# A change to a kernel

A Trainium2 kernel in raw Bass for eight cores. Each change is traced through the code before it is run; then its result is given, and at the end why.

## The inputs

The reference program's inputs, by name, type and shape, before any split over the cores:

~~~text
L0_attn_hidden_states: float32 [2, 512, 512]
L0_attn_w_qa: float32 [512, 192]
L0_attn_g_qa: float32 [192]
L0_attn_w_qb: float32 [192, 6144]
L0_attn_w_kva: float32 [512, 128]
L0_attn_g_kva: float32 [64]
L0_attn_w_kvb: float32 [64, 8192]
L0_attn_w_o: float32 [4096, 512]
L0_ffn_lora_A: float32 [8, 16, 512]
L0_ffn_lora_B: float32 [8, 512, 16]
L0_ffn_W: float32 [512, 512]
L0_ffn_bias: float32 [512]
L0_ffn_lora_weights: float32 [8]
L0_c: float32 [2, 512]
L0_wmod: float32 [512, 3072]
~~~

## The kernel

This version passes the check below. Parts that the changes do not touch are left out, as marked.

~~~python
from contextlib import ExitStack
import numpy as np
import concourse.bass as bass
from concourse import mybir
CORES = 8
B, S, H = 2, 512, 512
NH = 32
QR, KVR, RD, ND, VD = 192, 64, 64, 128, 128
P = 128
KT = S // P
HC = H // P
QRB = QR - P
LAT = QR + KVR + RD
WQ_COLS = QR + KVR
GH = 4
G = NH // GH
SECTIONS = 6
SCALING = (ND + RD) ** -0.5
EPS_LN, EPS_RMS = 1e-5, 1e-6
SHIFT_A, SCALE_A, GATE_A, SHIFT_B, SCALE_B, GATE_B = range(SECTIONS)
WARM_UP = 16
KEEP_WARM = 3
KEEP_WARM_EARLY = 4
KEEP_WARM_LATE = 5
PIECES = (slice(0, H // 2), slice(H // 2, 3 * H // 4), slice(3 * H // 4, H))
T_LAG = 3
WO_LAG = 7
O_LAG = 10
PROBS = 6
RAW_WQ = 3
WO_RING = 6
W_RING = 4
EARLY_ABSORB = 4
ABSORBED_IN = {3: 4, 5: 5, 11: 6, 15: 7}
GATE_A_AT, GATE_B_AT = 6, 19
GATE_STEPS = (7, 10, 14), (20, 22, 27)
SUM_AT = {GATE_A: 0, SHIFT_B: 1, GATE_B: 2, SCALE_B: 0}
SUMMED_IN = {GATE_A: (-2, -1, 0, 0), SHIFT_B: (10, 11, 11, 12), GATE_B: (15, 15, 18, 18), SCALE_B: (23, 26, 30, 31)}
def build(nc, x, c_col, w_lat, g_lat_q, g_lat_k, wq_pack, rope_pack, wv_pack, wo_pack, w_mod,
          lora_a, lora_b, lora_w, w_ffn, bias, ident_in, rope_q, rope_k, out):
    fp32 = mybir.dt.float32
    f32r = mybir.dt.float32r
    ALU = mybir.AluOpType
    ACT = mybir.ActivationFunctionType
    AX_X = mybir.AxisListType.X
    ctx = ExitStack()
    with ctx:
        def sb(name, shape, dt=fp32, where=ctx):
            return where.enter_context(nc.sbuf_tensor(name, shape, dt))
        def sem(name):
            return ctx.enter_context(nc.semaphore(name))
        ident = sb("ident", [P, P])
        x_own = sb("x_own", [P, H])
        ropeq = sb("ropeq", [P, 2, RD])
        ropek = sb("ropek", [P, 2, KT, RD])
        gq = sb("gq", [P, 2])
        gk = sb("gk", [P, KVR])
        bias_b = sb("bias_b", [P, H])
        c_in = sb("c_in", [P, HC])
        e_col = sb("e_col", [P, HC])
        s_col = sb("s_col", [P, HC])
        ones = sb("ones", [P, P])
        mod_col = sb("mod_col", [P, 4, HC])
        stats = sb("stats", [P, KT, 6])
        mv = sb("mv", [P, KT, 2])
# ... lines 66 to 71 left out
        mod_sum = sb("mod_sum", [P, 3, H])
        gates = sb("gates", [P, 2, H])
        kt_hi = sb("kt_hi", [P, S], f32r)
        kt_lo = sb("kt_lo", [P, S], f32r)
# ... lines 76 to 119 left out
        lora_b_sb = sb("lora_b_sb", [P, H])
        lora_w_sb = sb("lora_w_sb", [P, 1])
        w_ffn_sb = sb("w_ffn_sb", [P, HC, H])
        lora_h = sb("lora_h", [P, P])
        late = ExitStack()
        x2 = sb("x2", [P, H], where=late)
# ... lines 126 to 130 left out
        ps = [ctx.enter_context(nc.psum_tensor(f"ps{i}", [P, S], fp32)) for i in range(8)]
        s_bank, t_bank, pv_bank, q_bank, v_bank, o_bank = ps[0:2], ps[2:4], ps[4], ps[5], ps[6], ps[7]
        turn_bank, q_lat_bank, mod_bank = ps[0:4], ps[4], ps[5]
        kv_bank, kt_bank = (ps[6], ps[2]), ps[0:2]
        ld_c, ld_ident, ld_lat_q, ld_lat_k, ld_rope, ld_gain, ld_bias, ld_lora, ld_ffn, stored = (
            sem(n) for n in ("ld_c", "ld_ident", "ld_lat_q", "ld_lat_k", "ld_rope", "ld_gain", "ld_bias", "ld_lora", "ld_ffn",
                             "stored"))
        ld_x = [sem(f"ld_x{t}") for t in range(KT)]
        ld_mod = [[sem(f"ld_mod{s}_{k}") for k in range(HC)] for s in range(SECTIONS)]
        ld_wq, ld_rw, ld_wvo = ([sem(f"{n}{g}") for g in range(G)] for n in ("ld_wq", "ld_rw", "ld_wvo"))
        dve_step, pool_step = sem("dve_step"), sem("pool_step")
        ones_ready, e_ready, silu_ready, shift_ready, var_ready, sd_ready, xn_act, xn_dve, turned, mod_done, mod_ready = (
            sem(n) for n in ("ones_ready", "e_ready", "silu_ready", "shift_ready", "var_ready", "sd_ready", "xn_act", "xn_dve",
                             "turned", "mod_done", "mod_ready"))
        own_modulated, rest_act, rest_dve = (sem(n) for n in ("own_modulated", "rest_act", "rest_dve"))
        q_lat_done, kv_done, q_squared, k_squared, q_nrm, k_nrm, q_tok_ready, kp_ready, kc_ready = (
            sem(n) for n in ("q_lat_done", "kv_done", "q_squared", "k_squared", "q_nrm", "k_nrm",
                             "q_tok_ready", "kp_ready", "kc_ready"))
        scale_act, scale_added = sem("scale_act"), sem("scale_added")
        scale_summed, k_rope_copied, k_roped = (sem(n) for n in ("scale_summed", "k_rope_copied", "k_roped"))
        q_lat_turned, k_turned, qlat_hi, qlat_lo, kt_hi_ready, kt_lo_ready = (
            sem(n) for n in ("q_lat_turned", "k_turned", "qlat_hi", "qlat_lo", "kt_hi_ready", "kt_lo_ready"))
        absorbed, w_hi_ready, w_lo_ready, rope_hi_ready, rope_lo_ready = (
            sem(n) for n in ("absorbed", "w_hi_ready", "w_lo_ready", "rope_hi_ready", "rope_lo_ready"))
        q_done, q_copied, q_roped, qt_done, q_hi_ready, q_lo_ready = (
            sem(n) for n in ("q_done", "q_copied", "q_roped", "qt_done", "q_hi_ready", "q_lo_ready"))
        s_done, max_ready, exp_done, rec_ready, normed, normed_dve, t_done, t_hi_ready, t_lo_ready = (
            sem(n) for n in ("s_done", "max_ready", "exp_done", "rec_ready", "normed", "normed_dve", "t_done", "t_hi_ready",
                             "t_lo_ready"))
        pv_done, x_ready, v_done, v_hi_ready, v_lo_ready, wo_hi_ready, wo_lo_ready, o_done = (
            sem(n) for n in ("pv_done", "x_ready", "v_done", "v_hi_ready", "v_lo_ready", "wo_hi_ready", "wo_lo_ready",
                             "o_done"))
        chunk_summed = sem("chunk_summed")
        mod2_ready = sem("mod2_ready")
        o_half, w_ffn_gated = sem("o_half"), sem("w_ffn_gated")
        wo_lo_dve, gate_size = sem("wo_lo_dve"), sem("gate_size")
        pv_half, mod_summed, mod_used, extra_copied, gate_abs, gate_ready, lora_b_ready = (
            sem(n) for n in ("pv_half", "mod_summed", "mod_used", "extra_copied", "gate_abs", "gate_ready",
                             "lora_b_ready"))
        x2_ready, var2_ready, sd2_ready, xn2_ready, turned2, h2_act, h2_dve, lora_done, lora_ready, xb_ready = (
            sem(n) for n in ("x2_ready", "var2_ready", "sd2_ready", "xn2_ready", "turned2", "h2_act", "h2_dve",
                             "lora_done", "lora_ready", "xb_ready"))
        ffn_done, y_ready = sem("ffn_done"), sem("y_ready")
        block = ctx.enter_context(nc.Block())
        def slots():
            return range(NH)
        def tokens(t):
            return x_own[:, :] if t == 0 else x_rest[:, t - 1, :]
        def group_in(g):
            return g if 0 <= g < G else None
        def absorb_bank(g):
            return (o_bank, t_bank[1], o_bank, v_bank)[g] if g < EARLY_ABSORB else v_bank
        def key_half(k):
            tiles = slice(2 * k, 2 * k + 2)
            return tiles, slice(2 * k * P, 2 * (k + 1) * P), kv_bank[k][:, 0:2 * P].rearrange("p (t d) -> p t d", d=P)
        def copied_before(i):
            return 2 if GATE_B_AT < i else 0
        def on_vector(i):
            return i >= WO_LAG and i % GH == GH - 1
        def split_on_vector(m):
            return m in (NH - 5, NH - 3, NH - 1)
        def wo_split_by(m):
            before = sum(split_on_vector(n) for n in range(m + 1))
            return (wo_lo_dve, before) if split_on_vector(m) else (wo_lo_ready, m + 1 - before)
        def ffn_bank(k):
            return (t_bank[1], pv_bank, v_bank)[k][:, 0:PIECES[k].stop - PIECES[k].start]
        def queries_by(g):
            return g + 2 if g >= 0 else 0
        def query_part(g, half):
            heads = slice(2 * half, 2 * half + 2) if g == 0 else slice(0, GH)
            return (half + 1 if g == 0 else queries_by(g), heads, slice(heads.start * P, heads.stop * P),
                    q_lat_bank if g == 0 and half else q_bank)
        def values_of(g):
            return v_hi[:, g % 2, :], v_lo[:, g % 2, :]
        def normed_by(i):
            before = sum(on_vector(n) for n in range(i + 1))
            return (normed_dve, before) if on_vector(i) else (normed, i + 1 - before)
        def wait_count(eng, semaphore, count):
            if count > 0:
                eng.wait_ge(semaphore, count)
        @block.sync
        def _(sp):
            def load_wq(g):
                if g >= RAW_WQ:
                    sp.wait_ge(absorbed, g - RAW_WQ + 1)
                    sp.wait_ge(rope_lo_ready, 2 * (g - RAW_WQ + 1))
                sp.dma_start(wq_in[:, g % RAW_WQ], wq_pack[g]).then_inc(ld_wq[g], 16)
                sp.dma_start(rope_in[:, g % RAW_WQ], rope_pack[g]).then_inc(ld_rw[g], 16)
            def load_wo(g):
                if g >= 2:
                    sp.wait_ge(v_done, g - 1)
                    sp.wait_ge(wo_lo_ready, GH * (g - 1))
                sp.dma_start(wv_in[:, g % 2], wv_pack[g]).then_inc(ld_wvo[g], 16)
                sp.dma_start(wo_in[:, g % 2], wo_pack[g]).then_inc(ld_wvo[g], 16)
            def load_mod(section, sections_before):
                wait_count(sp, mod_summed, sections_before)
                for k in range(HC):
                    sp.dma_start(wm[:, k, :], w_mod[section, :, k, :]).then_inc(ld_mod[section][k], 16)
            sp.dma_start(c_in[:, :], c_col).then_inc(ld_c, 16)
            sp.dma_start(x_own[:, :], x[0:P, :]).then_inc(ld_x[0], 16)
            sp.dma_start(ident[:, :], ident_in).then_inc(ld_ident, 16)
            for place, section in enumerate((SCALE_A, SHIFT_A)):
                for k in range(HC):
                    sp.dma_start(wm_a[:, place, k, :], w_mod[section, :, k, :]).then_inc(ld_mod[section][k], 16)
            for t in range(1, KT):
                sp.dma_start(x_rest[:, t - 1, :], x[t * P:(t + 1) * P, :]).then_inc(ld_x[t], 16)
            sp.dma_start(w_l[:, :, 0:QR], w_lat[:, :, 0:QR]).then_inc(ld_lat_q, 16)
            sp.dma_start(w_l[:, :, QR:LAT], w_lat[:, :, QR:LAT]).then_inc(ld_lat_k, 16)
            load_wq(0)
            sp.dma_start(gq[:, :], g_lat_q).then_inc(ld_gain, 16)
            sp.dma_start(gk[:, :], g_lat_k.partition_broadcast(P)).then_inc(ld_gain, 16)
            sp.dma_start(ropek[:, :, :, :], rope_k).then_inc(ld_rope, 16)
            sp.dma_start(ropeq[:, :, :], rope_q).then_inc(ld_rope, 16)
            load_mod(GATE_A, 0)
            for g in range(1, RAW_WQ):
                load_wq(g)
            load_wq(3)
            load_wo(0)
            load_wq(4)
            load_wo(1)
            for g in range(5, G):
                load_wq(g)
            for g in range(2, G):
                if g <= 4:
                    load_mod((SHIFT_B, GATE_B, SCALE_B)[g - 2], g + 1)
                load_wo(g)
                if g == 5:
                    sp.dma_start(bias_b[:, :], bias.partition_broadcast(P)).then_inc(ld_bias, 16)
                    sp.dma_start(lora_a_sb[:, :, :], lora_a).then_inc(ld_lora, 16)
                    sp.dma_start(lora_b_sb[:, :], lora_b).then_inc(ld_lora, 16)
                    sp.dma_start(lora_w_sb[:, :], lora_w).then_inc(ld_lora, 16)
                    sp.dma_start(w_ffn_sb[:, :, :], w_ffn).then_inc(ld_ffn, 16)
            for k, cols in enumerate(PIECES):
                sp.wait_ge(y_ready, k + 1)
                sp.dma_start(out[:, cols], y[:, cols]).then_inc(stored, 16)
            sp.wait_ge(stored, 16 * len(PIECES))
        @block.tensor
        def _(pe):
            mm = nc.tensor.matmul
            turn = nc.tensor.transpose
            def mod_columns(bank, col, place):
                for n in range(HC):
                    last = mm(bank[:, col + n:col + n + 1], mod_sum[:, place, n * P:(n + 1) * P], ones[:, 0:1],
                              start=True, stop=True)
                return last
            def mod_rows(bank, place):
                return mm(bank[:, :], ones[:, :], mod_sum[:, place, :], start=True, stop=True)
            def absorb(g):
                pe.wait_ge(ld_wq[g], 16)
                bank = absorb_bank(g)
                for h in range(GH):
                    w_k = wq_in[:, g % RAW_WQ, h, QR:WQ_COLS]
                    mm(bank[:, h * P:h * P + KVR], wq_in[:, g % RAW_WQ, h, 0:P], w_k, start=True, stop=True)
                    last = mm(bank[0:QRB, h * P + KVR:(h + 1) * P], wq_in[:, g % RAW_WQ, h, P:QR], w_k,
                              start=True, stop=True)
                last.then_inc(absorbed, 1)
            def query(g, half=0):
# ... lines 288 to 295 left out
                else:
                    pe.wait_ge(q_lo_ready, queries_by(g - 1))
                hi_a = wh[:, g % W_RING, 0, heads].rearrange("p h d -> p (h d)")
                lo_a = wl[:, g % W_RING, heads].rearrange("p h d -> p (h d)")
# ... lines 300 to 306 left out
            def turn_query(g, half=0):
                count, heads, _, bank = query_part(g, half)
                pe.wait_ge(q_roped, count)
                for h in range(heads.start, heads.stop):
                    last = turn(bank[:, h * P:(h + 1) * P], qs[:, h, :], ident[:, :])
                last.then_inc(qt_done, 1)
            def keep_warm(count, bank=o_bank):
                for _ in range(count):
                    mm(bank[:, 0:P], ones[:, :], ones[:, :], start=True, stop=True)
            def key_latents(t):
                for c in range(HC):
                    last = mm(kv_bank[t // 2][:, t % 2 * P:(t % 2 + 1) * P], h_t[:, c, t * P:(t + 1) * P], w_l[:, c, QR:LAT],
                              start=(c == 0), stop=(c == HC - 1))
                if t % 2:
                    last.then_inc(kv_done, 1)
            def turn_keys(k):
                pe.wait_ge(kp_ready, k + 1)
                pe.wait_ge(k_roped, k + 1)
                for t in range(2):
                    last = turn(kt_bank[k][:, t * P:(t + 1) * P], kp[:, 2 * k + t, :], ident[:, :])
                last.then_inc(k_turned, 1)
# ... lines 328 to 330 left out
            def turn_tokens(t):
                pe.wait_ge(xn_act if t < 2 else xn_dve, t + 1 if t < 2 else t - 1)
                for c in range(HC):
                    last = turn(turn_bank[c][:, t * P:(t + 1) * P], xn[:, t, c * P:(c + 1) * P], ident[:, :])
                last.then_inc(turned, 1)
# ... lines 336 to 346 left out
            keep_warm(KEEP_WARM)
            pe.wait_ge(mod_summed, 2)
            mod_columns(mod_bank, HC, 1).then_inc(mod_done, 1)
            keep_warm(KEEP_WARM)
            pe.wait_ge(ld_lat_q, 16)
# ... lines 352 to 375 left out
            def scores(i):
# ... lines 377 to 379 left out
                if new_queries:
                    pe.wait_ge(q_hi_ready, count)
                if i == 0:
                    pe.wait_ge(kt_lo_ready, 1)
# ... lines 384 to 387 left out
                if new_queries:
                    pe.wait_ge(q_lo_ready, count)
                mm(bank[:, :], q_lo[:, g % 2, cols], kt_hi[:, :], start=False, stop=False)
                if i == 0:
                    pe.wait_ge(kt_lo_ready, 2)
                mm(bank[:, :], q_hi[:, g % 2, cols], kt_lo[:, :], start=False, stop=True).then_inc(s_done, 1)
            def turn_probs(i):
                pe.wait_ge(*normed_by(i))
                if i == 1:
                    pe.wait_ge(w_lo_ready, 2 * 2)
                wait_count(pe, t_lo_ready, i - 1)
                for j in range(KT):
                    last = turn(t_bank[i % 2][:, j * P:(j + 1) * P], probs[:, i % PROBS, j * P:(j + 1) * P], ident[:, :])
                last.then_inc(t_done, 1)
            def weigh_latents(g, part):
                if part is pt_hi:
                    pe.wait_ge(t_hi_ready, GH * (g + 1))
                    if g == 0:
                        pe.wait_ge(kc_ready, 2)
                    wait_count(pe, x_ready, g)
                else:
                    pe.wait_ge(t_lo_ready, GH * (g + 1))
                for j in range(KT):
                    last = mm(pv_bank[:, :], kc[:, j, :], part[:, g % 2, j].rearrange("p h q -> p (h q)"),
                              start=(part is pt_hi and j == 0), stop=(part is pt_lo and j == KT - 1))
                last.then_inc(pv_half if part is pt_hi else pv_done, 1)
            def values(g):
                pe.wait_ge(ld_wvo[g], 32)
                pe.wait_ge(x_ready, g + 1)
                wait_count(pe, v_lo_ready, g)
                wait_count(pe, w_lo_ready, 2 * min(G, EARLY_ABSORB + g + 2))
                wait_count(pe, extra_copied, copied_before(GH * (g + 2) + 1))
                for h in range(GH):
                    cols = slice(h * P, (h + 1) * P)
                    last = mm(v_bank[:, cols], wv_in[:, g % 2, h, :], x_sb[:, cols], start=True, stop=True)
                last.then_inc(v_done, 1)
            def project(m):
                g, h = divmod(m, GH)
                if h == 0:
                    pe.wait_ge(v_hi_ready, g + 1)
                    pe.wait_ge(v_lo_ready, g + 1)
                if m == 0:
                    pe.wait_ge(extra_copied, 1)
                pe.wait_ge(*wo_split_by(m))
                cols, r = slice(h * P, (h + 1) * P), m % WO_RING
                hi, lo = values_of(g)
                mm(o_bank[:, :], lo[:, cols], wo_hi[:, r, :], start=(m == 0), stop=False)
                mm(o_bank[:, :], hi[:, cols], wo_lo[:, r, :], start=False, stop=False)
                mm(o_bank[:, :], hi[:, cols], wo_hi[:, r, :], start=False, stop=(m == NH - GH - 1)).then_inc(o_done, 1)
            def project_last_group():
                hi, lo = values_of(G - 1)
                pe.wait_ge(v_hi_ready, G)
                pe.wait_ge(v_lo_ready, G)
                for k in range(2):
                    pe.wait_ge(exp_done, NH)
                    half = slice(k * H // 2, (k + 1) * H // 2)
                    for h in range(GH):
                        m = NH - GH + h
                        pe.wait_ge(*wo_split_by(m))
                        cols, r = slice(h * P, (h + 1) * P), m % WO_RING
                        bank = s_bank[k][:, 0:H // 2]
                        mm(bank, lo[:, cols], wo_hi[:, r, half], start=(h == 0), stop=False)
                        mm(bank, hi[:, cols], wo_lo[:, r, half], start=False, stop=False)
                        last = mm(bank, hi[:, cols], wo_hi[:, r, half], start=False, stop=(h == GH - 1))
                    last.then_inc(o_half, 1)
            for i in slots():
                g, r = divmod(i, GH)
# ... lines 455 to 457 left out
                if i + 2 in (2, 3):
                    pe.wait_ge(w_lo_ready, 2 * (i + 1))
                    absorb(i + 2)
                if r == 0 and group_in(g + 1):
                    query(g + 1)
                if r == 1 and group_in(g - 2) is not None:
                    values(g - 2)
                if r < 2 and i >= O_LAG:
                    project(i - O_LAG)
                if r == 2 and group_in(g + 1):
                    turn_query(g + 1)
                if r == 2 and i >= O_LAG:
                    project(i - O_LAG)
                if r >= 2 and group_in(g - 1) is not None:
                    weigh_latents(g - 1, (pt_hi, pt_lo)[r - 2])
                if r == 3 and i >= O_LAG:
                    project(i - O_LAG)
                if i in ABSORBED_IN:
                    wait_count(pe, v_lo_ready, g - 1)
                    wait_count(pe, w_lo_ready, 2 * ABSORBED_IN[i])
                    absorb(ABSORBED_IN[i])
                if i == GATE_A_AT:
                    pe.wait_ge(mod_summed, 3)
                    mod_rows(o_bank, SUM_AT[GATE_A]).then_inc(mod_used, 1)
                if i == GATE_B_AT:
                    pe.wait_ge(v_lo_ready, g - 1)
                    pe.wait_ge(w_lo_ready, 2 * G)
                    pe.wait_ge(mod_summed, 5)
                    mod_rows(v_bank, SUM_AT[GATE_B]).then_inc(mod_used, 1)
            first_left = NH - O_LAG
            turn_probs(NH - 3)
            project(first_left)
            turn_probs(NH - 2)
            project(first_left + 1)
            turn_probs(NH - 1)
            values(G - 2)
            weigh_latents(G - 1, pt_hi)
            weigh_latents(G - 1, pt_lo)
            project(first_left + 2)
            values(G - 1)
            for m in range(first_left + 3, NH - GH):
                project(m)
            project_last_group()
            pe.wait_ge(v_lo_ready, G)
            pe.wait_ge(mod_summed, 6)
            mod_columns(v_bank, 0, SUM_AT[SCALE_B])
            mod_columns(v_bank, HC, SUM_AT[SHIFT_B]).then_inc(mod_used, 1)
            keep_warm(KEEP_WARM_LATE, q_bank)
            for c in range(HC):
                pe.wait_ge(xn2_ready, c // 2 + 1)
                last = turn(s_bank[c // 2][:, c % 2 * P:(c % 2 + 1) * P], xn2[:, c * P:(c + 1) * P], ident[:, :])
                if c % 2:
                    last.then_inc(turned2, 1)
            keep_warm(KEEP_WARM - 1, q_bank)
            pe.wait_ge(ld_lora, 48)
            for c in range(HC):
                pe.wait_ge(h2_dve if c < 2 else h2_act, c % 2 + 1)
                last = mm(t_bank[0][:, 0:P], lora_a_sb[:, c, :], h2[:, c, :], start=(c == 0), stop=(c == HC - 1))
            last.then_inc(lora_done, 1)
            for k, cols in enumerate(PIECES):
                bank = ffn_bank(k)
                for c in range(HC):
                    if k == 0:
                        pe.wait_ge(w_ffn_gated, c + 1)
                    mm(bank, h2[:, c, :], w_ffn_sb[:, c, cols], start=(c == 0), stop=False)
                if k == 0:
                    pe.wait_ge(lora_ready, 1)
                    pe.wait_ge(lora_b_ready, 2)
                mm(bank, lora_h[:, :], lora_b_sb[:, cols], start=False, stop=True).then_inc(ffn_done, 1)
        @block.vector
        def _(dve):
            v = nc.vector
            chain = [0]
            def link(ins):
                chain[0] += 1
                ins.then_inc(dve_step, 1)
                dve.wait_ge(dve_step, chain[0])
            dve.wait_ge(ones_ready, 2)
            dve.wait_ge(e_ready, 1)
            link(v.tensor_scalar(e_col[:, :], e_col[:, :], 1.0, None, ALU.add))
            link(v.reciprocal(e_col[:, :], e_col[:, :]))
            v.tensor_tensor(s_col[:, :], c_in[:, :], e_col[:, :], ALU.mult).then_inc(silu_ready, 1)
            def sum_chunk(place, rows, k, cols=slice(0, H)):
                total = mod_sum[:, place, cols]
                if k == 0:
                    return v.tensor_scalar(total, rows, s_col[:, 0:1], None, ALU.mult)
                return v.scalar_tensor_tensor(total, rows, s_col[:, k:k + 1], total, ALU.mult, ALU.add)
            def norm_tokens(n):
                tiles = (range(1), range(1, KT))[n]
                for t in tiles:
                    dve.wait_ge(ld_x[t], 16)
                    last = v.bn_stats(stats[:, t, :], tokens(t))
                link(last)
                for t in tiles:
                    last = v.bn_aggr(mv[:, t, :], stats[:, t, :])
                last.then_inc(var_ready, 1)
            def norm_scales(n):
                part = (slice(0, 1), slice(1, KT))[n]
                dve.wait_ge(var_ready, n + 1)
                dve.wait_ge(sd_ready, n + 1)
                link(v.reciprocal(rs[:, part], sd[:, part]))
                v.scalar_tensor_tensor(shift[:, part], mv[:, part, 0], -1.0, rs[:, part], ALU.mult,
                                       ALU.mult).then_inc(shift_ready, 1)
# ... lines 561 to 584 left out
            def absorbed_low(g):
                dve.wait_ge(w_hi_ready, 2 * (g + 1))
                bank = absorb_bank(g)
                parts = bank[:, :].rearrange("p (h a d) -> p a h d", a=2, d=KVR)
                v.tensor_tensor(wl[:, g % W_RING, :, 0:KVR], parts[:, 0], wh[:, g % W_RING, 0, :, 0:KVR].bitcast(fp32),
                                ALU.subtract).then_inc(w_lo_ready, 1)
                v.tensor_tensor(wh[QRB:P, g % W_RING, 1, :, 0:KVR], parts[0:QRB, 1],
                                wh[0:QRB, g % W_RING, 1, :, 0:KVR].bitcast(fp32), ALU.subtract).then_inc(w_lo_ready, 1)
            def rope_query(g, which=0):
                count, heads, _, _ = query_part(g, which)
                dve.wait_ge(q_copied, count)
                def by_head(table):
                    return table.unsqueeze(1).broadcast_to((P, heads.stop - heads.start, table.shape[1]))
                half = RD // 2
                v.tensor_tensor(q_cos[:, heads, :], qs[:, heads, KVR:P], by_head(ropeq[:, 0, :]), ALU.mult)
                v.tensor_tensor(q_sin[:, heads, 0:half], qs[:, heads, KVR + half:P], by_head(ropeq[:, 1, 0:half]),
                                ALU.mult)
                link(v.tensor_tensor(q_sin[:, heads, half:RD], qs[:, heads, KVR:KVR + half],
                                     by_head(ropeq[:, 1, half:RD]), ALU.mult))
                v.tensor_tensor(qs[:, heads, KVR:P], q_cos[:, heads, :], q_sin[:, heads, :], ALU.add).then_inc(q_roped, 1)
            def query_low(g, half=0):
                count, _, cols, bank = query_part(g, half)
                dve.wait_ge(q_hi_ready, count)
                v.tensor_tensor(q_lo[:, g % 2, cols], bank[:, cols], q_hi[:, g % 2, cols].bitcast(fp32),
                                ALU.subtract).then_inc(q_lo_ready, 1)
            def sum_sections(i):
                for n, (section, summed_in) in enumerate(SUMMED_IN.items()):
                    for k in range(HC):
                        if summed_in[k] != i:
                            continue
                        dve.wait_ge(ld_mod[section][k], 16)
                        if k == 0 and section == SCALE_B:
                            dve.wait_ge(gate_ready, 1)
                        if k > 0:
                            dve.wait_ge(chunk_summed, (HC - 1) * n + k)
                        sum_chunk(SUM_AT[section], wm[:, k, :], k).then_inc(chunk_summed if k < HC - 1 else mod_summed, 1)
            dve.wait_ge(q_nrm, 1)
            link(v.tensor_scalar(nrm[:, 0:1], nrm[:, 0:1], QR ** -0.5 / SCALING, EPS_RMS / SCALING, ALU.mult, ALU.add))
# ... lines 623 to 628 left out
            for c in range(2):
                v.tensor_scalar(h_t[:, c, P:S], turn_bank[c][:, P:S], mod_col[:, 0, c:c + 1],
                                mod_col[:, 1, c:c + 1], ALU.mult, ALU.add).then_inc(rest_dve, 1)
            dve.wait_ge(mod_done, 1)
            sum_sections(-2)
# ... lines 634 to 638 left out
            def norm_keys(k):
                tiles, _, lat = key_half(k)
                sums = slice(1 + 2 * k, 3 + 2 * k)
                dve.wait_ge(k_nrm, k + 1)
                link(v.tensor_scalar(nrm[:, sums], nrm[:, sums], KVR ** -0.5, EPS_RMS, ALU.mult, ALU.add))
                link(v.reciprocal(rms[:, sums], nrm[:, sums]))
                for t in range(2):
                    last = v.scalar_tensor_tensor(kp[:, 2 * k + t, 0:KVR], lat[:, t, 0:KVR],
                                                  rms[:, 1 + 2 * k + t:2 + 2 * k + t], gk[:, :], ALU.mult, ALU.mult)
                last.then_inc(kp_ready, 1)
            def keys_low(k):
                _, keys, _ = key_half(k)
                dve.wait_ge(kt_hi_ready, k + 1)
                v.tensor_tensor(kt_lo[:, keys], kt_bank[k][:, 0:2 * P], kt_hi[:, keys].bitcast(fp32),
                                ALU.subtract).then_inc(kt_lo_ready, 1)
# ... lines 654 to 663 left out
            def finish_gate(kind, step):
# ... lines 665 to 671 left out
                else:
                    dve.wait_ge(extra_copied, kind + 1)
                    dve.wait_ge(gate_size, kind + 1)
                    v.scalar_tensor_tensor(gate, gate, -1.0, size, ALU.add, ALU.mult).then_inc(gate_ready, 1)
            def finish_gates(i, steps):
                for kind in range(2):
                    for step in steps:
                        if GATE_STEPS[kind][step] == i:
                            finish_gate(kind, step)
            def normalise(i):
                b = i % PROBS
                dve.wait_ge(exp_done, i + 1)
                v.reciprocal(row_rec[:, b:b + 1], row_sum[:, b:b + 1]).then_inc(rec_ready, 1)
                if on_vector(i):
                    dve.wait_ge(rec_ready, i + 1)
                    v.tensor_scalar(probs[:, b, :], probs[:, b, :], row_rec[:, b:b + 1], None,
                                    ALU.mult).then_inc(normed_dve, 1)
            def probs_low(i):
                g, h = divmod(i, GH)
                dve.wait_ge(t_hi_ready, i + 1)
                v.tensor_tensor(pt_lo[:, g % 2, :, h, :], t_bank[i % 2][:, :].rearrange("p (j q) -> p j q", q=P),
                                pt_hi[:, g % 2, :, h, :].bitcast(fp32), ALU.subtract).then_inc(t_lo_ready, 1)
            def values_low(g):
                hi, lo = values_of(g)
                dve.wait_ge(v_hi_ready, g + 1)
                v.tensor_tensor(lo, v_bank[:, :], hi.bitcast(fp32), ALU.subtract).then_inc(v_lo_ready, 1)
            def wo_low(m):
                dve.wait_ge(wo_hi_ready, m + 1)
                v.tensor_tensor(wo_lo[:, m % WO_RING, :], wo_in[:, m // GH % 2, m % GH, :],
                                wo_hi[:, m % WO_RING, :].bitcast(fp32), ALU.subtract).then_inc(wo_lo_dve, 1)
# ... lines 702 to 731 left out
            dve.wait_ge(ld_lora, 48)
            v.tensor_scalar(lora_b_sb[:, :], lora_b_sb[:, :], lora_w_sb[:, 0:1], 2.0, ALU.mult,
                            ALU.mult).then_inc(lora_b_ready, 1)
            values_low(G - 1)
            wo_low(NH - 1)
            dve.wait_ge(gate_ready, 1)
            dve.wait_ge(o_done, NH - GH)
            link(v.tensor_tensor(x2[:, :], o_bank[:, :], gates[:, 0, :], ALU.mult))
            link(v.tensor_tensor(x2[:, :], x2[:, :], x_own[:, :], ALU.add))
            halves = [slice(k * H // 2, (k + 1) * H // 2) for k in range(2)]
            for k, cols in enumerate(halves):
                dve.wait_ge(o_half, k + 1)
                v.tensor_tensor(y[:, cols], s_bank[k][:, 0:H // 2], gates[:, 0, cols], ALU.mult).then_inc(dve_step, 1)
                chain[0] += 1
                if k == 1:
                    dve.wait_ge(x2_ready, 1)
                    v.bn_stats(stats[:, 0, :], x2[:, halves[0]])
                dve.wait_ge(dve_step, chain[0])
                v.tensor_tensor(x2[:, cols], x2[:, cols], y[:, cols], ALU.add).then_inc(x2_ready, 1)
            dve.wait_ge(x2_ready, 2)
            link(v.bn_stats(stats[:, 1, :], x2[:, halves[1]]))
            v.bn_aggr(mv[:, 0, :], stats[:, 0:2, :].rearrange("p k s -> p (k s)")).then_inc(var2_ready, 1)
            dve.wait_ge(sd2_ready, 1)
            link(v.reciprocal(rs[:, 0:1], sd[:, 0:1]))
            for k in range(2):
                cols = slice(k * H // 2, (k + 1) * H // 2)
                v.tensor_scalar(xn2[:, cols], x2[:, cols], mv[:, 0, 0:1], rs[:, 0:1], ALU.subtract,
                                ALU.mult).then_inc(xn2_ready, 1)
            dve.wait_ge(turned2, 1)
            dve.wait_ge(mod2_ready, 2)
            for c in range(2):
                v.tensor_scalar(h2[:, c, :], s_bank[0][:, c * P:(c + 1) * P], mod_col[:, 2, c:c + 1],
                                mod_col[:, 3, c:c + 1], ALU.mult, ALU.add).then_inc(h2_dve, 1)
            dve.wait_ge(gate_ready, 2)
            dve.wait_ge(lora_b_ready, 1)
            v.tensor_tensor(lora_b_sb[:, :], lora_b_sb[:, :], gates[:, 1, :], ALU.mult).then_inc(lora_b_ready, 1)
            dve.wait_ge(xb_ready, 1)
            for k, cols in enumerate(PIECES):
                dve.wait_ge(ffn_done, k + 1)
                v.tensor_tensor(y[:, cols], ffn_bank(k), x2[:, cols], ALU.add).then_inc(y_ready, 1)
        @block.scalar
        def _(act):
            a = nc.scalar
            act.wait_ge(ld_c, 16)
            a.activation(e_col[:, :], c_in[:, :], ACT.Exp, scale=-1.0).then_inc(e_ready, 1)
            def deviations(n):
                part = (slice(0, 1), slice(1, KT))[n]
                act.wait_ge(var_ready, n + 1)
                a.activation(sd[:, part], mv[:, part, 1], ACT.Sqrt, bias=eps_ln[:, :]).then_inc(sd_ready, 1)
            def norm_tile(n):
                act.wait_ge(shift_ready, n + 1)
                a.activation(xn[:, n, :], tokens(n), ACT.Identity, scale=rs[:, n:n + 1],
                             bias=shift[:, n:n + 1]).then_inc(xn_act, 1)
            def modulate(chunks, cols, done):
                for c in chunks:
                    a.activation(h_t[:, c, cols], turn_bank[c][:, cols], ACT.Identity, scale=mod_col[:, 0, c:c + 1],
                                 bias=mod_col[:, 1, c:c + 1]).then_inc(done, 1)
            deviations(0)
            norm_tile(0)
            act.wait_ge(silu_ready, 1)
            for k in range(HC):
                act.wait_ge(ld_mod[SCALE_A][k], 16)
                rows = wm_a[:, 0, k, 0:H // 2]
                a.activation(rows, rows, ACT.Copy, scale=s_col[:, k:k + 1]).then_inc(scale_act, 1)
            act.wait_ge(mod_done, 1)
            a.activation(mod_col[:, 0, :], mod_bank[:, 0:HC], ACT.Identity, bias=ones[:, 0:1]).then_inc(mod_ready, 1)
            a.activation(mod_col[:, 1, :], mod_bank[:, HC:2 * HC], ACT.Copy).then_inc(mod_ready, 1)
            act.wait_ge(turned, 1)
            act.wait_ge(mod_ready, 2)
# ... lines 801 to 804 left out
            def rope_high(g):
                act.wait_ge(ld_rw[g], 16)
                wait_count(act, q_done, queries_by(g - W_RING))
                a.activation(wh[:, g % W_RING, :, :, KVR:P], rope_in[:, g % RAW_WQ], ACT.Copy).then_inc(rope_hi_ready, 1)
            def absorbed_high(g):
                act.wait_ge(absorbed, g + 1)
                wait_count(act, q_done, queries_by(g - W_RING))
                bank = absorb_bank(g)
                parts = bank[:, :].rearrange("p (h a d) -> p a h d", a=2, d=KVR)
                a.activation(wh[:, g % W_RING, 0, :, 0:KVR], parts[:, 0], ACT.Copy).then_inc(w_hi_ready, 1)
                a.activation(wh[0:QRB, g % W_RING, 1, :, 0:KVR], parts[0:QRB, 1], ACT.Copy).then_inc(w_hi_ready, 1)
            def copy_query(g, half=0):
                count, heads, cols, bank = query_part(g, half)
                act.wait_ge(q_done, count)
                wait_count(act, qt_done, queries_by(g - 1))
                a.activation(qs[:, heads, :], bank[:, cols].rearrange("p (h d) -> p h d", d=P),
                             ACT.Copy).then_inc(q_copied, 1)
            def query_high(g, half=0):
                count, _, cols, bank = query_part(g, half)
                act.wait_ge(qt_done, count)
                wait_count(act, s_done, GH * (g - 1))
                a.activation(q_hi[:, g % 2, cols], bank[:, cols], ACT.Copy).then_inc(q_hi_ready, 1)
            act.wait_ge(q_lat_done, 1)
            a.activation(kp[:, 0:2, :].rearrange("p t d -> p (t d)")[:, 0:QR], q_lat_bank[:, 0:QR], ACT.Square, accum_out=ssq[:, 0:1]).then_inc(q_squared, 1)
# ... lines 829 to 839 left out
            def square_keys(k):
                tiles, _, lat = key_half(k)
                sums = slice(1 + 2 * k, 3 + 2 * k)
                act.wait_ge(kv_done, k + 1)
                a.activation(k_raw[:, tiles, :], lat[:, :, KVR:P], ACT.Copy).then_inc(k_rope_copied, 1)
                for t in range(2):
                    col = 1 + 2 * k + t
                    a.activation(sq_k[:, 2 * k + t, :], lat[:, t, 0:KVR], ACT.Square,
                                 accum_out=ssq[:, col:col + 1]).then_inc(k_squared, 1)
                act.wait_ge(k_squared, 2 * (k + 1))
                a.activation(nrm[:, sums], ssq[:, sums], ACT.Sqrt).then_inc(k_nrm, 1)
            def keys_high(k):
                _, keys, _ = key_half(k)
                act.wait_ge(k_turned, k + 1)
                a.activation(kt_hi[:, keys], kt_bank[k][:, 0:2 * P], ACT.Copy).then_inc(kt_hi_ready, 1)
            square_keys(0)
            square_keys(1)
# ... lines 857 to 865 left out
            def split_wo(m):
                if m % GH == 0:
                    act.wait_ge(ld_wvo[m // GH], 32)
                wait_count(act, o_done, m - WO_RING + 1)
                a.activation(wo_hi[:, m % WO_RING, :], wo_in[:, m // GH % 2, m % GH, :], ACT.Copy).then_inc(wo_hi_ready, 1)
            def copy_weighed(g):
                act.wait_ge(pv_done, g + 1)
                wait_count(act, v_done, g)
                a.activation(x_sb[:, :], pv_bank[:, :], ACT.Copy).then_inc(x_ready, 1)
            def values_high(g):
                act.wait_ge(v_done, g + 1)
                wait_count(act, o_done, GH * (g - 1))
                a.activation(values_of(g)[0], v_bank[:, :], ACT.Copy).then_inc(v_hi_ready, 1)
            def probs_high(i):
                g, h = divmod(i, GH)
                act.wait_ge(t_done, i + 1)
                if h == 0:
                    wait_count(act, pv_done, g - 1)
                a.activation(pt_hi[:, g % 2, :, h, :], t_bank[i % 2][:, :].rearrange("p (j q) -> p j q", q=P),
                             ACT.Copy).then_inc(t_hi_ready, 1)
            for i in slots():
                g, r = divmod(i, GH)
                if r == 0 and group_in(g - 2) is not None:
                    copy_weighed(g - 2)
                if i - 1 in ABSORBED_IN:
# ... lines 891 to 893 left out
                if i >= T_LAG:
                    probs_high(i - T_LAG)
                if r == 1 and group_in(g - 2) is not None:
                    values_high(g - 2)
                act.wait_ge(max_ready, i + 1)
                wait_count(act, t_done, i - PROBS + 1)
                a.activation(probs[:, i % PROBS, :], s_bank[i % 2][:, :], ACT.Exp,
                             bias=neg_max[:, i % PROBS:i % PROBS + 1],
                             accum_out=row_sum[:, i % PROBS:i % PROBS + 1]).then_inc(exp_done, 1)
                if r == 0 and group_in(g + 1):
                    copy_query(g + 1)
                if i + 2 in (2, 3):
                    rope_high(i + 2)
                    absorbed_high(i + 2)
                if r == 2 and group_in(g + 1):
                    query_high(g + 1)
                if i + 1 in ABSORBED_IN:
                    rope_high(ABSORBED_IN[i + 1])
                if i in (GATE_A_AT, GATE_B_AT):
                    kind = (GATE_A_AT, GATE_B_AT).index(i)
                    act.wait_ge(mod_used, kind + 1)
                    a.activation(mod_sum[:, SUM_AT[(GATE_A, GATE_B)[kind]], :], (o_bank, v_bank)[kind][:, :], ACT.Abs).then_inc(gate_abs, 1)
            copy_weighed(G - 2)
            probs_high(NH - 3)
            split_wo(NH - 7)
            probs_high(NH - 2)
            split_wo(NH - 6)
            probs_high(NH - 1)
            values_high(G - 2)
            split_wo(NH - 5)
            split_wo(NH - 4)
            copy_weighed(G - 1)
            split_wo(NH - 3)
            values_high(G - 1)
            split_wo(NH - 2)
            split_wo(NH - 1)
            a.activation(table[:, :], ssq[:, 0:1], ACT.Sqrt)
            act.wait_ge(var2_ready, 1)
            a.activation(sd[:, 0:1], mv[:, 0, 1:2], ACT.Sqrt, bias=eps_ln[:, :]).then_inc(sd2_ready, 1)
            act.wait_ge(mod_used, 3)
            a.activation(mod_col[:, 2, :], v_bank[:, 0:HC], ACT.Identity, bias=ones[:, 0:1]).then_inc(mod2_ready, 1)
            a.activation(mod_col[:, 3, :], v_bank[:, HC:2 * HC], ACT.Copy).then_inc(mod2_ready, 1)
            act.wait_ge(turned2, 2)
            act.wait_ge(mod2_ready, 2)
            for c in range(2, HC):
                a.activation(h2[:, c, :], s_bank[1][:, (c - 2) * P:(c - 1) * P], ACT.Identity,
                             scale=mod_col[:, 2, c:c + 1], bias=mod_col[:, 3, c:c + 1]).then_inc(h2_act, 1)
            act.wait_ge(lora_done, 1)
            a.activation(lora_h[:, :], t_bank[0][:, 0:P], ACT.Copy).then_inc(lora_ready, 1)
        @block.gpsimd
        def _(pool):
            gp = nc.gpsimd
            chain = [0]
            def link(ins):
                chain[0] += 1
                ins.then_inc(pool_step, 1)
                pool.wait_ge(pool_step, chain[0])
            gp.memset(ones[:, :], 1.0).then_inc(ones_ready, 1)
            gp.memset(eps_ln[:, :], EPS_LN).then_inc(ones_ready, 1)
            part = [wm_a[:, 0, k, 0:H // 2] for k in range(HC)]
            total = mod_sum[:, 0, 0:H // 2]
            pool.wait_ge(scale_act, 2)
            gp.tensor_tensor(total, part[0], part[1], ALU.add).then_inc(scale_added, 1)
            def rope_low(g):
                pool.wait_ge(rope_hi_ready, g + 1)
                raw = rope_in[:, g % RAW_WQ]
                gp.tensor_tensor(wl[:, g % W_RING, :, KVR:P], raw[:, 0], wh[:, g % W_RING, 0, :, KVR:P].bitcast(fp32),
                                 ALU.subtract).then_inc(rope_lo_ready, 1)
                pool.wait_ge(rope_lo_ready, 2 * g + 1)
                gp.tensor_tensor(wh[QRB:P, g % W_RING, 1, :, KVR:P], raw[QRB:P, 1],
                                 wh[QRB:P, g % W_RING, 1, :, KVR:P].bitcast(fp32), ALU.subtract).then_inc(rope_lo_ready, 1)
                pool.wait_ge(rope_lo_ready, 2 * g + 2)
            def rope_keys(k):
                tiles, _, _ = key_half(k)
                half = RD // 2
                pool.wait_ge(k_rope_copied, k + 1)
                gp.tensor_tensor(kp[:, tiles, KVR:P], k_raw[:, tiles, :], ropek[:, 0, tiles, :], ALU.mult)
                gp.tensor_tensor(k_rot[:, tiles, 0:half], k_raw[:, tiles, half:RD], ropek[:, 1, tiles, 0:half], ALU.mult)
                link(gp.tensor_tensor(k_rot[:, tiles, half:RD], k_raw[:, tiles, 0:half], ropek[:, 1, tiles, half:RD],
                                      ALU.mult))
                gp.tensor_tensor(kp[:, tiles, KVR:P], kp[:, tiles, KVR:P], k_rot[:, tiles, :],
                                 ALU.add).then_inc(k_roped, 1)
            rope_low(0)
            pool.wait_ge(ld_rope, 32)
            rope_keys(0)
            rope_keys(1)
            rope_low(1)
            pool.wait_ge(kp_ready, 2)
            gp.tensor_copy(kc[:, :, 0:KVR], kp[:, :, 0:KVR]).then_inc(kc_ready, 1)
            pool.wait_ge(kc_ready, 1)
            gp.tensor_tensor(kc[:, :, KVR:P], kp[:, :, 0:KVR], kc[:, :, 0:KVR].bitcast(fp32),
                             ALU.subtract).then_inc(kc_ready, 1)
            def wo_low(m):
                pool.wait_ge(wo_hi_ready, m + 1)
                gp.tensor_tensor(wo_lo[:, m % WO_RING, :], wo_in[:, m // GH % 2, m % GH, :],
                                 wo_hi[:, m % WO_RING, :].bitcast(fp32), ALU.subtract).then_inc(wo_lo_ready, 1)
            for i in slots():
                g, r = divmod(i, GH)
                n = i - 1
                if n >= 0 and not on_vector(n):
                    pool.wait_ge(rec_ready, n + 1)
                    gp.tensor_tensor(probs[:, n % PROBS, :], probs[:, n % PROBS, :],
                                     row_rec[:, n % PROBS:n % PROBS + 1].broadcast_to((P, S)),
                                     ALU.mult).then_inc(normed, 1)
                if i + 1 in (2, 3):
                    rope_low(i + 1)
                if i >= WO_LAG:
                    wo_low(i - WO_LAG)
                if i - 1 in ABSORBED_IN:
                    rope_low(ABSORBED_IN[i - 1])
            for m in range(NH - WO_LAG, NH):
                if not split_on_vector(m):
                    wo_low(m)
            pool.wait_ge(gate_ready, 2)
            pool.wait_ge(ld_bias, 16)
            link(gp.tensor_tensor(bias_b[:, :], bias_b[:, :], gates[:, 1, :], ALU.mult))
            pool.wait_ge(ld_ffn, 16)
            for c in range(HC):
                gp.tensor_tensor(w_ffn_sb[:, c, :], w_ffn_sb[:, c, :], gates[:, 1, :], ALU.mult).then_inc(w_ffn_gated, 1)
            pool.wait_ge(xn2_ready, 2)
            gp.tensor_tensor(x2[:, :], x2[:, :], bias_b[:, :], ALU.add).then_inc(xb_ready, 1)
def rope_tables():
    exponent = np.arange(0, RD, 2, dtype=np.float32) / np.float32(RD)
    inv_freq = np.float32(1.0) / np.power(10000.0, exponent.astype(np.float64)).astype(np.float32)
    angle = np.outer(np.arange(S, dtype=np.float32), inv_freq).astype(np.float32).astype(np.float64)
    cos = np.concatenate([np.cos(angle)] * 2, -1)
    sin = np.concatenate([-np.sin(angle), np.sin(angle)], -1)
    return np.stack([cos, sin]).reshape(2, KT, P, RD).transpose(2, 0, 1, 3).astype(np.float32)
def kernel(**inputs):
    import concourse.bacc as bacc
    from concourse.bass_utils import run_bass_kernel_spmd as run
    a = {name[3:]: np.asarray(value) for name, value in inputs.items()}
    def by_partition(w):
        return w.reshape(-1, P, w.shape[-1]).swapaxes(0, 1)
    w_qb = a["attn_w_qb"].reshape(QR, G, GH, ND + RD)
    w_kvb = a["attn_w_kvb"].reshape(KVR, G, GH, ND + VD)
    rows = np.r_[0:QR, P:QR]
    nope_t = w_qb[..., :ND].transpose(1, 3, 2, 0)
    w_k_t = w_kvb[..., :ND].transpose(1, 3, 2, 0)
    rope = w_qb[rows, :, :, ND:].reshape(2, P, G, GH, RD).transpose(2, 1, 0, 3, 4)
    w_v = w_kvb[np.r_[0:KVR, 0:KVR], :, :, ND:].transpose(1, 0, 2, 3)
    g_qa = a["attn_g_qa"]
    lora_w = a["ffn_lora_weights"]
    shared = {
        "w_lat": by_partition(np.concatenate([a["attn_w_qa"], a["attn_w_kva"]], 1)),
        "g_lat_q": np.stack([g_qa[:P], np.tile(g_qa[P:], 2)], 1),
# ... lines 1040 to 1057 left out
    for core in range(CORES):
# ... lines 1059 to 1069 left out
    args = [nc.dram_tensor(name, value.shape, mybir.dt.from_np(value.dtype), kind="ExternalInput").ap()
            for name, value in in_maps[0].items()]
    out = nc.dram_tensor("out", (P, H), mybir.dt.float32, kind="ExternalOutput").ap()
# ... lines 1073 to 1076 left out
~~~

## The check

Each version is built for the chip and then run in the instruction-level simulator with its race detector on. The run must end, and the outputs must be finite and agree with the reference within bounds. A version can fail by a data race, a semaphore race, a deadlock, NaN or inf, wrong values, a read of memory that it has not written, or a refusal by the build. The simulator fills memory that was never written with NaN and refuses most reads of bytes that still belong to an earlier tile.

## Change 1, to the kernel above

~~~diff
--- before.py
+++ after.py
@@ -33,9 +33,9 @@
 EARLY_ABSORB = 4
 ABSORBED_IN = {3: 4, 5: 5, 11: 6, 15: 7}
 GATE_A_AT, GATE_B_AT = 6, 19
-GATE_STEPS = (7, 10, 14), (20, 22, 27)
+GATE_STEPS = (7, 10, 14), (20, 21, 22)
 SUM_AT = {GATE_A: 0, SHIFT_B: 1, GATE_B: 2, SCALE_B: 0}
-SUMMED_IN = {GATE_A: (-2, -1, 0, 0), SHIFT_B: (10, 11, 11, 12), GATE_B: (15, 15, 18, 18), SCALE_B: (23, 26, 30, 31)}
+SUMMED_IN = {GATE_A: (-2, -1, 0, 0), SHIFT_B: (10, 11, 11, 12), GATE_B: (15, 15, 18, 18), SCALE_B: (23, 24, 26, 27)}
 def build(nc, x, c_col, w_lat, g_lat_q, g_lat_k, wq_pack, rope_pack, wv_pack, wo_pack, w_mod,
           lora_a, lora_b, lora_w, w_ffn, bias, ident_in, rope_q, rope_k, out):
     fp32 = mybir.dt.float32
@@ -162,7 +162,7 @@
                              "o_done"))
         chunk_summed = sem("chunk_summed")
         mod2_ready = sem("mod2_ready")
-        o_half, w_ffn_gated = sem("o_half"), sem("w_ffn_gated")
+        o_half = sem("o_half")
         wo_lo_dve, gate_size = sem("wo_lo_dve"), sem("gate_size")
         pv_half, mod_summed, mod_used, extra_copied, gate_abs, gate_ready, lora_b_ready = (
             sem(n) for n in ("pv_half", "mod_summed", "mod_used", "extra_copied", "gate_abs", "gate_ready",
@@ -485,12 +485,18 @@
                     pe.wait_ge(mod_summed, 5)
                     mod_rows(v_bank, SUM_AT[GATE_B]).then_inc(mod_used, 1)
             first_left = NH - O_LAG
+            warm_bank = o_bank
             turn_probs(NH - 3)
             project(first_left)
             turn_probs(NH - 2)
             project(first_left + 1)
+            values(G - 2)
+            pe.wait_ge(q_hi_ready, queries_by(G - 1))
+            pe.wait_ge(q_lo_ready, queries_by(G - 1))
+            pe.wait_ge(mod_summed, 6)
+            mod_columns(q_bank, 0, SUM_AT[SCALE_B])
+            mod_columns(q_bank, HC, SUM_AT[SHIFT_B]).then_inc(mod_used, 1)
             turn_probs(NH - 1)
-            values(G - 2)
             weigh_latents(G - 1, pt_hi)
             weigh_latents(G - 1, pt_lo)
             project(first_left + 2)
@@ -498,17 +504,13 @@
             for m in range(first_left + 3, NH - GH):
                 project(m)
             project_last_group()
-            pe.wait_ge(v_lo_ready, G)
-            pe.wait_ge(mod_summed, 6)
-            mod_columns(v_bank, 0, SUM_AT[SCALE_B])
-            mod_columns(v_bank, HC, SUM_AT[SHIFT_B]).then_inc(mod_used, 1)
-            keep_warm(KEEP_WARM_LATE, q_bank)
+            keep_warm(KEEP_WARM_LATE, warm_bank)
             for c in range(HC):
                 pe.wait_ge(xn2_ready, c // 2 + 1)
                 last = turn(s_bank[c // 2][:, c % 2 * P:(c % 2 + 1) * P], xn2[:, c * P:(c + 1) * P], ident[:, :])
                 if c % 2:
                     last.then_inc(turned2, 1)
-            keep_warm(KEEP_WARM - 1, q_bank)
+            keep_warm(KEEP_WARM - 1, warm_bank)
             pe.wait_ge(ld_lora, 48)
             for c in range(HC):
                 pe.wait_ge(h2_dve if c < 2 else h2_act, c % 2 + 1)
@@ -517,12 +519,12 @@
             for k, cols in enumerate(PIECES):
                 bank = ffn_bank(k)
                 for c in range(HC):
-                    if k == 0:
-                        pe.wait_ge(w_ffn_gated, c + 1)
+                    if k == 0 and c == 0:
+                        pe.wait_ge(ld_ffn, 16)
                     mm(bank, h2[:, c, :], w_ffn_sb[:, c, cols], start=(c == 0), stop=False)
                 if k == 0:
                     pe.wait_ge(lora_ready, 1)
-                    pe.wait_ge(lora_b_ready, 2)
+                    pe.wait_ge(lora_b_ready, 1)
                 mm(bank, lora_h[:, :], lora_b_sb[:, cols], start=False, stop=True).then_inc(ffn_done, 1)
         @block.vector
         def _(dve):
@@ -763,12 +765,11 @@
                 v.tensor_scalar(h2[:, c, :], s_bank[0][:, c * P:(c + 1) * P], mod_col[:, 2, c:c + 1],
                                 mod_col[:, 3, c:c + 1], ALU.mult, ALU.add).then_inc(h2_dve, 1)
             dve.wait_ge(gate_ready, 2)
-            dve.wait_ge(lora_b_ready, 1)
-            v.tensor_tensor(lora_b_sb[:, :], lora_b_sb[:, :], gates[:, 1, :], ALU.mult).then_inc(lora_b_ready, 1)
-            dve.wait_ge(xb_ready, 1)
             for k, cols in enumerate(PIECES):
                 dve.wait_ge(ffn_done, k + 1)
-                v.tensor_tensor(y[:, cols], ffn_bank(k), x2[:, cols], ALU.add).then_inc(y_ready, 1)
+                link(v.tensor_tensor(y[:, cols], ffn_bank(k), gates[:, 1, cols], ALU.mult))
+                dve.wait_ge(xb_ready, 1)
+                v.tensor_tensor(y[:, cols], y[:, cols], x2[:, cols], ALU.add).then_inc(y_ready, 1)
         @block.scalar
         def _(act):
             a = nc.scalar
@@ -931,8 +932,8 @@
             act.wait_ge(var2_ready, 1)
             a.activation(sd[:, 0:1], mv[:, 0, 1:2], ACT.Sqrt, bias=eps_ln[:, :]).then_inc(sd2_ready, 1)
             act.wait_ge(mod_used, 3)
-            a.activation(mod_col[:, 2, :], v_bank[:, 0:HC], ACT.Identity, bias=ones[:, 0:1]).then_inc(mod2_ready, 1)
-            a.activation(mod_col[:, 3, :], v_bank[:, HC:2 * HC], ACT.Copy).then_inc(mod2_ready, 1)
+            a.activation(mod_col[:, 2, :], q_bank[:, 0:HC], ACT.Identity, bias=ones[:, 0:1]).then_inc(mod2_ready, 1)
+            a.activation(mod_col[:, 3, :], q_bank[:, HC:2 * HC], ACT.Copy).then_inc(mod2_ready, 1)
             act.wait_ge(turned2, 2)
             act.wait_ge(mod2_ready, 2)
             for c in range(2, HC):
@@ -1007,9 +1008,6 @@
             pool.wait_ge(gate_ready, 2)
             pool.wait_ge(ld_bias, 16)
             link(gp.tensor_tensor(bias_b[:, :], bias_b[:, :], gates[:, 1, :], ALU.mult))
-            pool.wait_ge(ld_ffn, 16)
-            for c in range(HC):
-                gp.tensor_tensor(w_ffn_sb[:, c, :], w_ffn_sb[:, c, :], gates[:, 1, :], ALU.mult).then_inc(w_ffn_gated, 1)
             pool.wait_ge(xn2_ready, 2)
             gp.tensor_tensor(x2[:, :], x2[:, :], bias_b[:, :], ALU.add).then_inc(xb_ready, 1)
 def rope_tables():
~~~

### Trace

1. The hunks, in order.
- Constants: the last two `GATE_STEPS` of gate B go from 22, 27 to 21, 22. `SUMMED_IN[SCALE_B]` goes from (23, 26, 30, 31) to (23, 24, 26, 27). Touched: `wm`, `mod_sum` places 0 and 2, `gates` row 1.
- Semaphores: `w_ffn_gated` is removed.
- Tensor tail: `warm_bank = o_bank` (`ps[7]`). `values(G - 2)` moves ahead of `turn_probs(NH - 1)`. Both `mod_columns` calls move ahead of it too and write `q_bank` (`ps[5]`) instead of `v_bank`, with new waits.
- Tensor end: the old `mod_columns` block and its waits are removed. Both late `keep_warm` calls write `o_bank` instead of `q_bank`.
- Feed-forward: the matmuls wait on `ld_ffn` 16 and on `lora_b_ready` 1.
- Vector: the gating of `lora_b_sb` is removed; `y = bank * gate` goes through `link`, then `y += x2`.
- Scalar: `mod_col` rows 2 and 3 are read from `q_bank`.
- GpSimd: the gating of `w_ffn_sb` is removed.

2. Can the earlier SCALE_B sums wait for ever? Slot 23 needs `ld_mod[SCALE_B][0]`. The load is issued at `g == 4` by `load_mod(..., 5)`, which needs `mod_summed` 5. The first two sections give 2, GATE_A 3, SHIFT_B 4, and GATE_B 5 at slot 18. The SP instructions ahead of it, `load_wo(3)`, need `v_done` 2 (slot 17) and `wo_lo_ready` 8 (GpSimd slot 14). All of this lies before slot 23. Chunks 1, 2 and 3 wait for `chunk_summed` 9+1, 9+2 and 9+3; the earlier three sections give 9 and each prior chunk gives one more. The last chunk makes `mod_summed` 6 at slot 27.

3. Does the sum overwrite gate A's data in place 0? `if k == 0 and section == SCALE_B: dve.wait_ge(gate_ready, 1)` still precedes it, and gate A's final step is in slot 14. Gate B uses place 2. Its steps keep their order 20, 21, 22. The body of `finish_gate` is partly left out, so its first steps cannot be checked. The printed last step waits on `extra_copied` 2 and `gate_size` 2.

4. Does moving `values(6)` close a cycle? It needs:
- `x_ready` 7. `copy_weighed(6)` is the first ScalarE instruction after the loop and waits on `pv_done` 7, given in PE slot 31 by `weigh_latents(6, pt_lo)`.
- `v_lo_ready` 6, already waited for by `project(20)` in slot 30.
- `ld_wvo[6]` 32. `load_wo(6)` needs `v_done` 5 and `wo_lo_ready` 20, reached by `wo_low(19)` at GpSimd slot 26.
- `w_lo_ready` 16 and `extra_copied` 2, both early.
None needs `turn_probs(31)`. ScalarE's `values_high(6)` still comes after `probs_high(31)`, whose `t_done` 32 arrives from PE without it. No cycle.

5. Is `q_bank` free at the new `mod_columns`? Its last users are group 7's queries. `queries_by(7)` is 9, and `query_part(7)` also gives 9. The PE waits `pe.wait_ge(q_hi_ready, queries_by(G - 1))` and the same on `q_lo_ready`, so both the ScalarE copy and the VectorE subtraction have finished. `copy_query(7)` came before, through `q_copied`, `q_roped` and `qt_done`. `mod_summed` 6 covers both sums. Afterwards the only reader is ScalarE behind `act.wait_ge(mod_used, 3)`, and mod_used counts 1 (gate A), 2 (gate B), 3. No later PE write names `q_bank`, so the columns survive.

6. The gate algebra. Before, weights, `lora_b_sb` and bias were each multiplied by gate B. Now the full product in PSUM is multiplied by `gates[:, 1, cols]` once, and `bias_b` is still gated on GpSimd. The result is the same up to rounding. `ld_ffn` 16 is the single DMA's full count, so `w_ffn_sb` is present. `lora_b_ready` 1 is given by the scaling with `lora_w_sb`, the only increment left.

7. The new vector chain. `link` waits for the product before `y[:, cols]` is read again. One PSUM input and one SBUF input are legal for VectorE. `xb_ready` 1 precedes the read of `x2`. Each store waits on `y_ready` k+1 and its columns are disjoint from the next piece. The earlier scratch use of `y` was read by the additions to `x2`, whose `x2_ready` 2 VectorE waits for. Closed.

8. Now the warm-up bank. `keep_warm` issues `mm(bank[:, 0:P], ones[:, :], ones[:, :], start=True, stop=True)` with no wait, so five matmuls overwrite `o_bank[:, 0:128]`. Who still reads `o_bank`? VectorE:
`dve.wait_ge(o_done, NH - GH)`
`link(v.tensor_tensor(x2[:, :], o_bank[:, :], gates[:, 0, :], ALU.mult))`
That is the accumulated projection of heads 0 to 27. What tells the PE that this read is over before the first late `keep_warm`?

9. The PE waits between `project(27)` and that call are all in `project_last_group`: `v_hi_ready` 8, `v_lo_ready` 8, `exp_done` 32, and `wo_split_by(m)` for m = 28 to 31. `split_on_vector` holds for 27, 29 and 31, so m = 31 gives `(wo_lo_dve, 3)`. The latest VectorE event waited for is therefore `wo_low(NH - 1)`. VectorE's order is `values_low(G - 1)`, `wo_low(NH - 1)`, wait `gate_ready`, wait `o_done` 28, then the read of `o_bank`. The read follows every increment the PE has observed. Halves k = 0 and k = 1 write `s_bank` and wait for nothing later. The `v_lo_ready` and `mod_summed` waits that stood before the call are gone, and neither covered this read anyway.

10. Could the 24 matmuls of the last group serve as a barrier? They take time while VectorE probably finishes, but no semaphore carries that. VectorE is free to be late, for example on its wait for `gate_ready`. The Trainium skill's page on PSUM says a TensorE write and a VectorE read in one bank and quadrant must be kept apart by semaphore, and that a collision gives wrong data. Here the bytes themselves overlap as well: columns 0 to 127 of `ps[7]`, all partitions.

11. Does the second call share the fault? `keep_warm(KEEP_WARM - 1, warm_bank)` follows `pe.wait_ge(xn2_ready, 2)`. `xn2` comes after the linked read of `o_bank`, so that call is ordered. Only the first call is exposed. The version before wrote `q_bank` there, whose readers had long finished.

12. The forecast. Loads, sums, `q_bank` reuse, moved `values` and gating all close, apart from the unseen part of `finish_gate`. The one fault is the first late `keep_warm` writing `o_bank` with no order against VectorE's read for `x2`. The missing edge is there on every schedule, so a race detector should report it; wrong values would need the matmuls to win in time, which is less likely. A data race on `ps[7]` is expected.

Verdict before the run: it fails with a data race (chance of passing: 4 in 100).

### Result

The version failed with a data race.

~~~text
PsumBankConflict: PSUM bank conflict (core 0): PE WRITE(ps7) and the earlier DVE READ(ps7) both use PSUM bank 7, partitions 0-31, and nothing orders them: the earlier instruction is DVE instruction #250 and engine PE is only synchronized with DVE instructions through #249.
Prior Instruction I-1688 : DVE TensorTensor wait:S[o_done]>=28 out=[dt.float32@x2_set:[[512, 128], [1, 512]]] in=[dt.float32@ps7_set:[[512, 128], [1, 512]], dt.float32@gates_set:[[1024, 128], [1, 512]]] op=AluOpType.mult  update:S[dve_step]++1
Current Instruction I-1149 :  PE Matmult out=[dt.float32@ps7_set:[[512, 128], [1, 128]]] in=[dt.float32@ones_set:[[128, 128], [1, 128]], dt.float32@ones_set:[[128, 128], [1, 128]]] start_tensor_calc=True stop_tensor_calc=True tile_size=(128, 128) tile_position=(0, 0) 
  F
~~~

## Trying a fix

Steps 8 and 9 found this: ps7 is `o_bank`, I-1149 is a [128, 128] matmul of the first late `keep_warm`, and I-1688, DVE #250, is the `x2` product. PE is synchronized only through #249. One repair is a bank whose readers PE has already awaited; `pv_bank` qualifies through `x_ready` 8.

~~~diff
--- before.py
+++ after.py
@@ -486,5 +486,5 @@
                     mod_rows(v_bank, SUM_AT[GATE_B]).then_inc(mod_used, 1)
             first_left = NH - O_LAG
-            warm_bank = o_bank
+            warm_bank = pv_bank
             turn_probs(NH - 3)
             project(first_left)
~~~

`values(G - 1)` waits for `x_ready` 8, so the last ScalarE read of `pv_bank` is over before either late `keep_warm`. Its next user is `ffn_bank(1)` on the same PE queue, opened with `start=True`. `q_bank` keeps its modulation columns and no wait is added. The remaining risk is another conflict that the first report hid, most likely in the unprinted lines of `finish_gate` with its earlier steps. Chance of passing: 90 in 100.

The patched version passed the check.

The run confirms that warming on `pv_bank` passes the whole check; it was not run on a chip. The patch cures the fault: the program now writes another bank, and the existing `x_ready` 8 wait orders ScalarE's last read of it. It adds no wait and gives up nothing of the change except the choice of `o_bank` for the late warm-up. Both late `keep_warm` calls use the variable, so no other place needs mending. The forecast's fear for `finish_gate` was a guess at left-out lines; no conflict appeared there.

## Why change 1 failed

The deciding rule is in the skill's PSUM page: different engines on one bank and quadrant need a semaphore. Before the change the late warm-up wrote `q_bank`, whose last readers the PE had already waited for in order to run the scores of group 7.

On a chip an overlap raises a collision and spoils reads, and `x2` feeds the output. Fifteen matmuls of the last group follow the PE's first wait for `wo_lo_dve` 3, so overlap would need a late VectorE; harm is possible, not certain, and not run.

The trace in hindsight. Steps 8 and 9 decided it. Two side claims are false. Step 2: "`v_done` 2 (slot 17)"; `values(1)` runs in slot 13. Step 10: VectorE may be late "on its wait for `gate_ready`"; that count of 1 comes from VectorE itself in slot 14, so the wait is already met. Neither changes the finding. Step 3 left `finish_gate` partly unseen; the patched version keeps its slots, which settles that doubt for the check only. Moved `values(6)`, the `q_bank` sums and the late gating also remain in the patched version. The trace named no second fault, and none showed.

To carry over. When warm-up matmuls are moved to another PSUM bank, find that bank's last read or write on each other engine and what orders it before them, such as a semaphore, incremented by that access or by a later compute instruction or a drain of that engine, that the PE waits for, directly or through another engine; a count given one instruction earlier on that engine's queue does not cover it.
